# A change to a kernel

A Trainium2 kernel in raw Bass. Each change is traced through the code before it is run; then its result is given, and at the end why.

## The kernel

This version passes the check below. Parts that the changes do not touch are left out, as marked.

~~~python
from contextlib import ExitStack
import concourse.bass as bass
from concourse import mybir
F32 = mybir.dt.float32
BF16 = mybir.dt.bfloat16
I32 = mybir.dt.int32
ALU = mybir.AluOpType
ACT = mybir.ActivationFunctionType
AX = mybir.AxisListType
P = 128
CT = 32
GT = 4
NG = CT // GT
HMAX = 4
# ... lines 15 to 19 left out
PARTS = 3
MG = 7
# ... lines 22 to 31 left out
def program(nc, x, src, dst, layers, ln_w, ln_b, out):
    N, F = x.shape
    E = src.shape[0]
    NB = ceil_div(N, P)
    OT = ceil_div(E, P)
    NC = ceil_div(OT + NB - 1, CT)
    NC += NC % 2
    NT = NC * CT
    TG = ceil_div(NT, P)
    NL = len(layers)
    HS = [lay["att"].shape[0] for lay in layers]
    FS = [h * F for h in HS]
    FP = [max(f, P) for f in FS]
    WR = [FP[l] + HS[l] for l in range(NL)]
    WS = [FS[l] + 2 * HS[l] for l in range(NL)]
    KI = [F] + FS[:-1]
# ... lines 48 to 53 stand in the diff
    LASTN = N - (NB - 1) * P
    NPAD = (OT + 1) * P - E
    W_DMAS = [0]
    for l in range(NL):
        W_DMAS.append(W_DMAS[-1] + 16 * (2 * KC[l] + HS[l]))
    W_DMAS = W_DMAS[1:]
    V_DMAS = 16 * 3
    STARTS = [NB * q // MG for q in range(MG + 1)]
    group_of = [q for q in range(MG) for _ in range(STARTS[q], STARTS[q + 1])]
    with ExitStack() as ctx:
        def sb(name, shape, dt=F32):
            return ctx.enter_context(nc.sbuf_tensor(name, shape, dt))
        def sem(name):
            return ctx.enter_context(nc.semaphore(name))
# ... lines 68 to 74 left out
        table = [dram(f"table{l}", (NB * P, WR[l])) for l in range(NL)]
        ring = sb("ring", [P, 2 * CT * WROW])
        acc = sb("acc", [P, NB, WSUM])
        xr_parts = sb("xr_parts", [P, PARTS, NB, FMAX], BF16)
        s_self = sb("s_self", [P, NB, HMAX])
# ... lines 80 to 84 left out
        ones = sb("ones", [P, P])
# ... lines 86 to 90 left out
        pen_f = sb("pen_f", [P, NC, P], BF16)
        pen_b = sb("pen_b", [P, NC, P], BF16)
        chunk_cont = sb("chunk_cont", [1, NC])
        row_pen_f = sb("row_pen_f", [1, NC, CT], BF16)
        row_pen_b = sb("row_pen_b", [1, NC, CT], BF16)
        heads_pen_f = sb("heads_pen_f", [1, HMAX, CT + 1])
        heads_pen_b = sb("heads_pen_b", [1, HMAX, CT])
        carry_pen_f = sb("carry_pen_f", [1, NC, CT], BF16)
        carry_pen_b = sb("carry_pen_b", [1, NC, CT], BF16)
# ... lines 100 to 104 left out
        weighted = sb("weighted", [P, 2, GT, WSUM])
# ... lines 106 to 112 left out
        prob_e = sb("prob_e", [P, 2, CT, HMAX])
        max_e = sb("max_e", [P, 2, CT, HMAX])
        run_in = sb("run_in", [1, HMAX, CT + 1])
        run_row = sb("run_row", [1, HMAX, CT + 1])
        back_row = sb("back_row", [1, HMAX, CT])
        carry_f = sb("carry_f", [1, HMAX, CT])
        carry_b = sb("carry_b", [1, HMAX, CT])
        boundary = sb("boundary", [1, 2, HMAX])
        first_hot = sb("first_hot", [1, P])
        carry_col = sb("carry_col", [P, 2 + HMAX])
        rescale = sb("rescale", [P, HMAX])
        bias_out = sb("bias_out", [P, FMAX])
        att_hi = sb("att_hi", [P, FMAX])
        att_lo = sb("att_lo", [P, FMAX])
        att_bd = sb("att_bd", [P, 2, HMAX])
        node_mask = sb("node_mask", [P, NB])
# ... lines 129 to 134 stand in the diff
        ps_s = ctx.enter_context(nc.psum_tensor("ps_s", [P, 2, 256], F32))
        ps_m = ctx.enter_context(nc.psum_tensor("ps_m", [P, 512], F32))
        ps_o = ctx.enter_context(nc.psum_tensor("ps_o", [P, 2, 512], F32))
        assert 2 * AREA + 4 * FMAX + 8 * NB * HMAX <= 2 * CT * WROW
        spare = ring[:, 2 * AREA:]
        weights = spare[:, 0:4 * FMAX].rearrange("p (k f) -> p k f", k=2)
        small = spare[:, 4 * FMAX:4 * FMAX + 8 * NB * HMAX].rearrange("p (k n) -> p k n", k=8)
        tmp = relu_z[:, :, :, :, :].rearrange("p a t k e -> p (a t k e)").rearrange("p (k f) -> p k f", f=FMAX)
        assert AREA + 4 * FMAX <= CT * WR[0] and max(WR) == WR[0] and (NC - 1) % 2 == 1
        bias_in, bias_rest = (ring[0:PARTS, AREA + k * 2 * FMAX:AREA + (k + 1) * 2 * FMAX] for k in range(2))
        PM_T, PM_L, PM_F, PM_C, PM_B = 0, P, 2 * P, 3 * P, 3 * P + 2
        PM_PROB, PM_MAX = PM_L, PM_F
# ... lines 147 to 161 left out
        x_room = sem("x_room")
        x_in = sem("x_in")
        att_room = sem("att_room")
        vectors_in = sem("vectors_in")
        weights_in = sem("weights_in")
        att_ready = sem("att_ready")
        bias_ready = sem("bias_ready")
        h_ready = sem("h_ready")
        turned = sem("turned")
        turned_out = sem("turned_out")
# ... lines 172 to 185 stand in the diff
        merge_exp = sem("merge_exp")
        merge_weights = sem("merge_weights")
        self_ready = sem("self_ready")
        stat_ready = sem("stat_ready")
        stat_sum = sem("stat_sum")
        x_again_room = sem("x_again_room")
        root_go = sem("root_go")
        root_done = sem("root_done")
        result_ready = sem("result_ready")
        result_out = sem("result_out")
# ... lines 196 to 208 left out
        columns = sem("columns")
        summed = sem("summed")
        flushed = sem("flushed")
        rescaled = sem("rescaled")
        block = ctx.enter_context(nc.Block())
        def area(which, width):
            o = which * AREA
            return ring[:, o:o + NB * width].rearrange("p (b f) -> p b f", b=NB)
        def turned_in(l):
            return ring[:, AREA:AREA + KC[l] * NB * P].rearrange("p (k n) -> p k n", k=KC[l])
# ... lines 219 to 224 stand in the diff
            v = ring[:, o:o + n]
            return v if dt == F32 else v.bitcast(dt)
        TP = TG * P
        dst_l, dst_f, junk = prep(0, EROW, I32), prep(EROW, EROW), prep(2 * EROW, EROW)
        PR = 3 * EROW
        dst_r, src_r = prep(PR, TP, I32), prep(PR + TP, TP, I32)
        loc_w, valid, key_w, src_w = (prep(PR + k * TP, TP) for k in (2, 3, 4, 5))
        loc_bf = ring[:, PR + 6 * TP:PR + 6 * TP + TP // 2].bitcast(BF16)
        o = PR + 7 * TP
        ge, ged = prep(o, TG * (NB - 1)), prep(o + TG * (NB - 1), TG * (NB - 1))
# ... lines 235 to 242 left out
        key_t = [ring[:, k * NC * P:(k + 1) * NC * P].rearrange("p (c e) -> p c e", c=NC) for k in range(3)]
        o = 3 * NC * P
# ... lines 245 to 247 left out
        def rows(l, x2, t, n):
            s = (x2 * CT + t) * WR[l]
            return ring[:, s:s + n * WR[l]].rearrange("p (t w) -> p t w", t=n)
# ... lines 251 to 256 left out
        def edge_phase(eng, l, run):
            b = l * NC
            for c, scores, softmax, old, new in ((b, True, False, False, False), (b + 1, True, True, False, True)):
                run((None, c), scores, softmax, slots((None, c), old, new))
            for k in range(2, NC):
                run((None, b + k), True, True, slots((None, b + k), True, True))
            for c, scores, softmax, old, new in ((b + NC, False, True, True, True), (b + NC + 1, False, False, True, False)):
# ... lines 264 to 273 left out
        def local(l, c, a, b):
            return lin(shift(c, -l * NC), a, b)
        def at_least(eng, s, value):
            if not isinstance(value, int) or value > 0:
                eng.wait_ge(s, value)
# ... lines 279 to 281 left out
        def _(sp):
# ... lines 283 to 296 left out
            with nc.allow_non_contiguous_dma(reason="one word per tile, once"):
# ... lines 298 to 308 left out
                for j, s in enumerate((0, -1, 1)):
                    view = key_d[P + s:P + s + NT * P].rearrange("(c t e) -> t c e", t=CT, e=P)
                    for h in range(HMAX):
# ... lines 312 to 317 left out
            def load_vectors(l):
                lay = layers[l]
                for q, name in enumerate(("bl", "br")):
                    sp.dma_start(bias_in[:, q * FS[l]:(q + 1) * FS[l]], broadcast(lay[name], PARTS)).then_inc(vectors_in, 16)
                sp.dma_start(att_hi[:, 0:FS[l]], broadcast(lay["att"].rearrange("h f -> (h f)"))).then_inc(vectors_in, 16)
            def load_weights(l):
                lay = layers[l]
                if l > 0:
                    sp.wait_ge(prepared, l * NC * NG)
                for q, name in enumerate(("Wl", "Wr")):
                    for k in range(KC[l]):
                        sp.dma_start(weights[0:KP[l], k, q * FS[l]:(q + 1) * FS[l]],
                                     lay[name][k * P:k * P + KP[l], :]).then_inc(weights_in, 16)
                with nc.allow_non_contiguous_dma(reason="a column of attention weights"):
                    for h in range(HS[l]):
                        a = h * F % P
                        sp.dma_start(att_bd[a:a + F, h * F // P, h:h + 1],
                                     lay["att"][h, :].rearrange("(f o) -> f o", o=1)).then_inc(weights_in, 16)
            def local_destinations(l, c, j):
                at_least(sp, oht_ready, lin(c, NG // 2, j - 1))
                sp.dma_start(locbc[:, j % 2, :],
                             loc_d[bass.ds(local(l, c, CT, j * 2 * GT), 2 * GT), :]
                             .rearrange("t e -> (t e)").rearrange("(o f) -> o f", o=1).partition_broadcast(P)[:, 0, :]
                             ).then_inc(loc_in[j % 2], 16)
            sp.wait_ge(att_room, 1)
            load_vectors(0)
            for l in range(NL):
# ... lines 345 to 351 stand in the diff
                if l == 0:
                    local_destinations(0, (None, 0), 0)
                for c in range(2):
                    for j in range(1, NG // 2 + 1):
                        local_destinations(l, (None, l * NC + c), j)
                for k in range(2, NC):
                    for j in range(1, NG // 2 + 1):
                        local_destinations(l, (None, l * NC + k), j)
                sp.wait_ge(prepared, (l + 1) * NC * NG - NG)
                if l < NL - 1:
                    load_vectors(l + 1)
                sp.dma_start(area(0, WR[l]), table[l].rearrange("(b p) f -> p b f", p=P)).then_inc(table_again, 16)
# ... lines 364 to 369 left out
            sp.dma_start(out[0:(NB - 1) * P, :].rearrange("(b p) f -> p b f", p=P),
                         area(1, F)[:, 0:NB - 1, :]).then_inc(result_out, 16)
            sp.dma_start(out[(NB - 1) * P:N, :], area(1, F)[0:LASTN, NB - 1, :]).then_inc(result_out, 16)
            sp.wait_ge(result_out, 32)
        @block.gpsimd
        def _(pool):
            n = [0]
            def link(ins):
                n[0] += 1
                ins.then_inc(pool_own, 1)
                pool.wait_ge(pool_own, n[0])
# ... lines 381 to 387 left out
            pool.memset(ones[:, :], 1.0)
            pool.memset(ones_rows[:, :], 1.0)
# ... lines 390 to 402 left out
            def gather(l, c, first):
# ... lines 404 to 408 left out
                for g in range(NG):
                    at_least(pool, prepared, lin(c, NG, g + 1 - 2 * NG))
# ... lines 411 to 416 left out
            def node_phase(l):
                fs = FS[l]
                pool.wait_ge(vectors_in, V_DMAS * (l + 1))
                pool.tensor_scalar(att_lo[:, 0:fs], att_hi[:, 0:fs], SLOPE_ATT, None, ALU.mult)
                link(pool.tensor_copy(bias_part[:, 0, 0:2 * fs], bias_in[:, 0:2 * fs]))
                pool.tensor_scalar(att_hi[:, 0:fs], att_hi[:, 0:fs], 1.0 - SLOPE_ATT, None, ALU.mult)
                link(pool.tensor_tensor(bias_rest[:, 0:2 * fs], bias_in[:, 0:2 * fs], bias_part[:, 0, 0:2 * fs], ALU.subtract))
                link(pool.tensor_copy(bias_part[:, 1, 0:2 * fs], bias_rest[:, 0:2 * fs]))
                link(pool.tensor_tensor(bias_rest[:, 0:2 * fs], bias_rest[:, 0:2 * fs], bias_part[:, 1, 0:2 * fs], ALU.subtract))
                pool.tensor_scalar(bias_rest[:, 0:2 * fs], bias_rest[:, 0:2 * fs], ident[0:PARTS, 2:3], None, ALU.mult)
                link(pool.tensor_scalar(bias_part[:, 0, 0:2 * fs], bias_part[:, 0, 0:2 * fs], ident[0:PARTS, 0:1], None, ALU.mult))
# ... lines 428 to 466 stand in the diff
                    gather(l, (None, l * NC + k), False)
            for q in range(MG):
                merge(NL - 1, q)
        @block.scalar
        def _(act):
            def relu(l, c, g):
                v = lin(c, NG, g)
                act.wait_ge(z_ready, lin(c, NG, g + 1))
                at_least(act, scored, lin(c, NG, g - 1))
                nk = FP[l] // P
                act.activation(relu_z[:, g % 2, :, 0:nk, :],
                               ps_z[:, g % 2, :, :].rearrange("p a b -> p (a b)")[:, 0:GT * nk * P]
# ... lines 479 to 483 left out
            def per_edge(l, c):
                act.wait_ge(sm_p, lin(c, SP_, 4))
                for d, o in ((prob_e, PM_PROB), (max_e, PM_MAX)):
                    act.activation(d[:, par(c), :, :], ps_m[:, o:o + P].rearrange("p (h t) -> p t h", h=HMAX),
                                   ACT.Copy).then_inc(sm_a, 1)
            def row_penalties(l, c):
                at_least(act, sm_v, lin(c, SV, 7 - SV))
                for d, v in ((heads_pen_f[:, :, 1:CT + 1], row_pen_f), (heads_pen_b[:, :, :], row_pen_b)):
                    ins = act.activation(d, v[:, bass.ds(local(l, c, 1, 0), 1), :].broadcast_to([1, HMAX, CT]), ACT.Copy)
                ins.then_inc(row_pen, 1)
            def weight_columns(l, c, g):
                h = HS[l]
                w = weighted[:, g % 2, :, :]
                act.wait_ge(sm_a, lin(c, SA, 4))
                at_least(act, summed, lin(c, CT, GT * (g - 1)))
                t = slice(g * GT, (g + 1) * GT)
                act.activation(w[:, :, 0:h * (F + 1)].rearrange("p t (h f) -> p t h f", h=h)[:, :, :, F],
                               prob_e[:, par(c), t, 0:h], ACT.Copy)
                act.activation(w[:, :, h * (F + 1):h * (F + 2)], max_e[:, par(c), t, 0:h],
                               ACT.Copy).then_inc(columns, 1)
# ... lines 504 to 515 left out
                        if soft and g == 4:
                            exponentials(l, shift(c, -1))
                return run
            act.wait_ge(lists_ready, 1)
            for l in range(NL):
                for b in range(NB + 2):
                    if b < NB:
                        act.wait_ge(turned, l * NB + b + 1)
                        act.activation(turned_in(l)[0:KP[l], :, b * P:(b + 1) * P],
                                       ps_z[0:KP[l], b % 4 // 2, b % 2, 0:KC[l] * P].rearrange("p (k n) -> p k n", k=KC[l]),
                                       ACT.Copy).then_inc(turned_out, 1)
# ... lines 527 to 536 stand in the diff
                    ins = act.activation(small[:, k, :], small[:, k, :], ACT.Exp)
                ins.then_inc(merge_exp, 1)
            for q, v in enumerate((tiny[:, 3:4], small[:, 2, 0:NB])):
                act.wait_ge(root_go, q + 1)
                act.activation(y_root(q), v, ACT.Sqrt).then_inc(root_done, 1)
        @block.tensor
        def _(pe):
            pe.wait_ge(const_ready, 2)
            pe.wait_ge(counts_ready, 1)
            pe.matmul(ps_m[:, 0:NB - 1], ones[0:EDIV, :], cnt[0:EDIV, :], start=True, stop=True).then_inc(counts_sum, 1)
            pe.wait_ge(keys_ready, 1)
            for g in range(TG):
                if g >= 2:
                    pe.wait_ge(taken, g - 1)
                for k, w in enumerate((loc_w, src_w)):
                    ins = pe.transpose(ps_o[:, g % 2, k * P:(k + 1) * P], w[:, g * P:(g + 1) * P], ident[:, :])
                ins.then_inc(prep_turned, 1)
            def z_tile(l, c, g, k, blk, scores_of):
                x2, nk = par(c), FP[l] // P
                z = ps_z[:, g % 2, :, :].rearrange("p a b -> p (a b)")
# ... lines 557 to 568 left out
                for q in range(nk):
                    for r in range(PARTS):
                        ins = pe.matmul(zk[q], xr_parts[:, r, bass.ds(blk, 1), q * P:(q + 1) * P].rearrange("p b f -> p (b f)"),
                                        oht[:, g // 2 % 2, (g % 2 * GT + k) * P:(g % 2 * GT + k + 1) * P],
                                        start=False, stop=(r == PARTS - 1 and q == nk - 1))
                if k == GT - 1:
                    ins.then_inc(z_ready, 1)
            def score_tile(l, c, g, k):
                h, nk = HS[l], FP[l] // P
                if k == 0:
                    if g == 0 and not (c[0] is None and c[1] == l * NC):
# ... lines 580 to 582 left out
                for q in range(nk):
                    ins = pe.matmul(s, relu_z[:, g % 2, k, q, :], att_bd[:, q, 0:h], start=(q == 0), stop=(q == nk - 1))
                if k == GT - 1:
                    ins.then_inc(scored, 1)
            def softmax(l, c, step):
                pe.wait_ge(sm_v, lin(c, SV, (1, 3, 12, 18)[step]))
                if step == 0:
                    at_least(pe, sm_a, lin(c, SA, 0))
                    ins = pe.transpose(ps_m[:, PM_T:PM_T + P], score[:, :], ident[:, :])
                elif step == 1:
                    pe.transpose(ps_m[0:1, PM_L:PM_L + P], run_fwd[:, P - 1:P], ident[:, :])
                    ins = pe.transpose(ps_m[0:1, PM_F:PM_F + P], run_bwd[:, 0:1], ident[:, :])
                elif step == 2:
                    for q, v in enumerate((carry_f, carry_b)):
                        pe.matmul(ps_m[:, PM_C + q:PM_C + q + 1], v[:, :, :].rearrange("o h t -> o (h t)"),
                                  ones[0:1, 0:1], start=True, stop=True)
                    ins = pe.matmul(ps_m[:, PM_B:PM_B + HMAX], first_hot[:, :], boundary[:, 1, :], start=True, stop=True)
                else:
                    pe.wait_ge(sm_a, lin(c, SA, 1))
                    pe.transpose(ps_m[:, PM_PROB:PM_PROB + P], prob_t[:, :], ident[:, :])
                    ins = pe.transpose(ps_m[:, PM_MAX:PM_MAX + P], max_last[:, :], ident[:, :])
                ins.then_inc(sm_p, 1)
            def sum_tile(l, c, g, k):
# ... lines 606 to 608 left out
                at_least(pe, flushed, lin(c, CT, g * GT + k - 1))
                pe.matmul(ps_o[:, k % 2, 0:WS[l]], oh[:, g % 2, k, :], weighted[:, g % 2, k, 0:WS[l]],
                          start=True, stop=True).then_inc(summed, 1)
            def run_chunk(l):
                def run(c, scores, soft, plan):
                    for g, _, sums, _ in plan:
# ... lines 615 to 617 left out
                        for k in range(GT):
# ... lines 619 to 622 left out
                            if sums:
                                sum_tile(l, *sums, k)
                        if soft and 0 < g <= SP_:
                            softmax(l, shift(c, -1), g - 1)
                return run
            def total(q):
                pe.wait_ge(stat_ready, q + 1)
                pe.matmul(ps_m[:, q:q + 1], ones[:, :], tiny[:, q:q + 1], start=True, stop=True).then_inc(stat_sum, 1)
            for l in range(NL):
                if l == 0:
                    pe.wait_ge(x_in, 32)
                pe.wait_ge(att_ready, l + 1)
                for b in range(NB + 1):
# ... lines 636 to 642 stand in the diff
                        ins.then_inc(turned, 1)
                    if b == 0:
                        pe.wait_ge(taken, TG)
                        continue
# ... lines 647 to 658 stand in the diff
        @block.vector
        def _(dve):
            n = [0]
            def link(ins):
                n[0] += 1
                ins.then_inc(dve_own, 1)
                dve.wait_ge(dve_own, n[0])
            dve.memset(acc[:, :, :], 0.0)
            dve.memset(run_row[:, :, :], -BIG)
            dve.memset(score[:, :], 0.0)
            dve.memset(heads_pen_f[:, :, :], -BIG)
# ... lines 670 to 675 left out
            dve.sem_inc(h_ready, MG)
            dve.wait_ge(dst_in, 16)
            link(dve.tensor_copy(dst_f[0:EDIV, :], dst_l[0:EDIV, :]))
            for b in range(1, NB):
                link(dve.tensor_scalar(junk[0:EDIV, :], dst_f[0:EDIV, :], float(b * P), None, ALU.is_lt))
                link(dve.tensor_reduce(cnt[0:EDIV, b - 1:b], junk[0:EDIV, :], AX.X, ALU.add))
# ... lines 682 to 689 left out
            link(dve.tensor_tensor_scan(cmod, cdelta, czero, 0.0, ALU.add, ALU.add))
            link(dve.tensor_tensor(cfloor, cfloor, cmod, ALU.add))
# ... lines 692 to 694 left out
            def wide(v):
                return v.unsqueeze(1).broadcast_to([P, TG, NB - 1])
            link(dve.tensor_tensor(ge3, tile_no[:, :].unsqueeze(2).broadcast_to([P, TG, NB - 1]), wide(cfloor), ALU.is_ge))
            link(dve.tensor_tensor(ged3, ge3, wide(cdelta), ALU.mult))
            link(dve.tensor_reduce(blk_f, ge3, AX.X, ALU.add))
            link(dve.tensor_reduce(run_f, ged3, AX.X, ALU.add))
            link(dve.tensor_tensor(run_f, tile_no[:, :], run_f, ALU.subtract))
# ... lines 702 to 707 left out
            link(dve.tensor_tensor(loc3, dst3, blk128.unsqueeze(2).broadcast_to([P, TG, P]), ALU.subtract))
# ... lines 709 to 711 left out
            link(dve.tensor_scalar(key_w, dst_r, 1.0, None, ALU.add))
            link(dve.tensor_tensor(key_w, key_w, valid, ALU.mult))
            link(dve.tensor_scalar(loc_w, loc_w, 1.0, None, ALU.add))
            link(dve.tensor_tensor(loc_w, loc_w, valid, ALU.mult))
            link(dve.tensor_scalar(loc_w, loc_w, -1.0, None, ALU.add))
# ... lines 717 to 725 left out
            dve.wait_ge(keys_in, 16 * (1 + 3 * HMAX + 2))
# ... lines 727 to 732 left out
            def penalty(o, v):
                link(dve.tensor_scalar(o, v, -1.0, BIG, ALU.add, ALU.mult))
# ... lines 735 to 744 left out
            link(dve.tensor_copy(chunk_cont[:, :], cont_before[:, :, 0]))
            dve.sem_inc(lists_ready, 1)
            def node_phase(l):
                hh, fs = HS[l], FS[l]
                if l > 0:
                    merge_weights_of(l - 1)
                    merge(l - 1, 0)
                tab = area(0, WR[l])
                if FP[l] > fs:
                    dve.memset(xr_parts[:, :, :, fs:FP[l]], 0.0)
# ... lines 755 to 791 stand in the diff
                dve.tensor_scalar(oht[:, j % 2, :], locbc[:, j % 2, :], iota_col[:, 0:1], None,
                                  ALU.is_equal).then_inc(oht_ready, 1)
            def softmax(l, c, step):
                def done(k):
                    dve.wait_ge(sm_v, lin(c, SV, k))
                hh = HS[l]
                cl = local(l, c, 1, 0)
                def of_chunk(v):
                    return v[:, bass.ds(cl, 1)]
                def flat(v):
                    return v.rearrange("p c e -> p (c e)")
                turned_score = ps_m[:, PM_T:PM_T + P]
                if step == 0:
                    dve.wait_ge(scored, lin(c, NG, NG))
                    dve.tensor_tensor(score[:, 0:hh * CT].rearrange("p (h t) -> p h t", h=hh),
                                      ps_s[:, par(c), 0:hh * CT].rearrange("p (h t) -> p h t", h=hh),
                                      rows(l, par(c), 0, CT)[:, :, FP[l]:FP[l] + hh].rearrange("p t h -> p h t"),
                                      ALU.add).then_inc(sm_v, 1)
                elif step == 1:
                    dve.wait_ge(sm_p, lin(c, SP_, 1))
                    dve.tensor_tensor_scan(run_fwd[:, :], flat(of_chunk(pen_f)), turned_score, -BIG,
                                           ALU.add, ALU.max).then_inc(sm_v, 1)
                    dve.tensor_tensor_scan(run_bwd[:, ::-1], flat(of_chunk(pen_b)), turned_score[:, ::-1],
                                           -BIG, ALU.add, ALU.max).then_inc(sm_v, 1)
                elif step == 2:
                    dve.wait_ge(sm_p, lin(c, SP_, 2))
                    dve.tensor_copy(run_in[:, :, 1:CT + 1], ps_m[0:1, PM_L:PM_L + P].rearrange("o (h t) -> o h t", h=HMAX)
# ... lines 819 to 822 left out
                    dve.tensor_tensor_scan(run_row[:, :, :].rearrange("o h t -> o (h t)"),
                                           heads_pen_f[:, :, :].rearrange("o h t -> o (h t)"),
                                           run_in[:, :, :].rearrange("o h t -> o (h t)"), -BIG,
                                           ALU.add, ALU.max).then_inc(sm_v, 1)
                    dve.tensor_tensor_scan(back_row[:, :, :].rearrange("o h t -> o (h t)")[:, ::-1],
                                           heads_pen_b[:, :, :].rearrange("o h t -> o (h t)")[:, ::-1],
                                           ps_m[0:1, PM_F:PM_F + P][:, ::-1], -BIG,
                                           ALU.add, ALU.max).then_inc(sm_v, 1)
                    done(6)
                    dve.tensor_tensor(carry_f[:, :, :], run_row[:, :, 0:CT],
                                      of_chunk(carry_pen_f).broadcast_to([1, HMAX, CT]), ALU.add).then_inc(sm_v, 1)
                    done(7)
                    dve.tensor_tensor(carry_b[:, :, 0:CT - 1], back_row[:, :, 1:CT],
                                      of_chunk(carry_pen_b)[:, :, 0:CT - 1].broadcast_to([1, HMAX, CT - 1]),
                                      ALU.add).then_inc(sm_v, 1)
                    dve.tensor_tensor(boundary[:, 0, :], run_in[:, :, 0], back_row[:, :, 0],
                                      ALU.subtract).then_inc(sm_v, 1)
# ... lines 840 to 844 left out
                else:
                    dve.wait_ge(sm_p, lin(c, SP_, 3))
                    dve.tensor_copy(carry_col[:, :], ps_m[:, PM_C:PM_B + HMAX]).then_inc(sm_v, 1)
                    done(13)
                    dve.tensor_tensor_scan(run_fwd[:, :], flat(of_chunk(pen_f)), turned_score, carry_col[:, 0:1],
                                           ALU.add, ALU.max).then_inc(sm_v, 1)
                    dve.tensor_tensor_scan(run_bwd[:, ::-1], flat(of_chunk(pen_b)), turned_score[:, ::-1],
                                           carry_col[:, 1:2], ALU.add, ALU.max).then_inc(sm_v, 1)
# ... lines 853 to 855 left out
                    dve.tensor_tensor(shifted[:, :], turned_score, edge_max[:, :], ALU.subtract).then_inc(sm_v, 1)
                    dve.scalar_tensor_tensor(out=max_last[:, ::-1], in0=flat(of_chunk(pen_b)), scalar=-1.0 / BIG,
                                             in1=edge_max[:, ::-1], op0=ALU.mult, op1=ALU.mult).then_inc(sm_v, 1)
            def one_hot(l, c, g):
                dve.tensor_tensor(oh[:, g % 2, :, :], iota_row[:, :].unsqueeze(1).broadcast_to([P, GT, P]),
                                  loc_e[:, bass.ds(local(l, c, CT, g * GT), GT)].unsqueeze(2).broadcast_to([P, GT, P]),
                                  ALU.is_equal)
            def weigh(l, c, g):
                hh = HS[l]
                dve.wait_ge(sm_a, lin(c, SA, 3))
                dve.tensor_tensor(weighted[:, g % 2, :, 0:hh * (F + 1)].rearrange("p t (h f) -> p t h f", h=hh)[:, :, :, 0:F],
                                  rows(l, par(c), g * GT, GT)[:, :, 0:FS[l]].rearrange("p t (h f) -> p t h f", h=hh),
                                  prob_e[:, par(c), g * GT:(g + 1) * GT, 0:hh].unsqueeze(3).broadcast_to([P, GT, hh, F]),
                                  ALU.mult).then_inc(prepared, 1)
            def flush(l, c, t, blk):
                hh = HS[l]
                if t == 0:
                    a = acc[:, bass.ds(blk, 1), 0:hh * (F + 1)].rearrange("p b (h f) -> p (b h) f", h=hh)
                    at_least(dve, flushed, lin(c, CT, 0))
                    dve.tensor_tensor(a, a, rescale[:, 0:hh].unsqueeze(2).broadcast_to([P, hh, F + 1]),
                                      ALU.mult).then_inc(rescaled, 1)
                    dve.wait_ge(rescaled, lin(c, 1, 1))
                a = acc[:, bass.ds(blk, 1), 0:WS[l]].rearrange("p b f -> p (b f)")
                at_least(dve, flushed, lin(c, CT, t))
                dve.wait_ge(summed, lin(c, CT, t + 1))
                dve.tensor_tensor(a, a, ps_o[:, t % 2, 0:WS[l]], ALU.add).then_inc(flushed, 1)
            def run_chunk(l):
                def run(c, scores, soft, plan):
                    for g, before, sums, ahead in plan:
                        if before and sums:
                            blks = blocks_of(dve, l, sums[0], sums[1] * GT - 1, GT)
                        elif sums:
                            blks = (None,) + blocks_of(dve, l, sums[0], sums[1] * GT, GT - 1)
                        elif before:
                            blks = blocks_of(dve, l, before[0], before[1] * GT + GT - 1, 1)
                        if scores and g == 0 and c[0] is None and c[1] == 0:
                            one_hot_t(l, c, 0)
                        if before:
# ... lines 894 to 900 stand in the diff
                        if ahead:
                            one_hot(l, *ahead)
                        if sums:
                            flush(l, sums[0], sums[1] * GT + 1, blks[2])
                        if ahead:
                            weigh(l, *ahead)
                        if sums:
                            flush(l, sums[0], sums[1] * GT + 2, blks[3])
                return run
            def merge_views(l):
                hh = HS[l]
                def v(k):
                    return small[:, k, :].rearrange("p (b h) -> p b h", b=NB)[:, :, 0:hh]
                return hh, FS[l], v, acc[:, :, 0:hh * (F + 1)].rearrange("p b (h f) -> p b h f", h=hh)
            def merge_weights_of(l):
                hh, fs, v, sums = merge_views(l)
                dve.wait_ge(flushed, (l + 1) * NT)
                l_acc, m_acc, self_ = sums[:, :, :, F], acc[:, :, hh * (F + 1):hh * (F + 2)], s_self[:, :, 0:hh]
                if l == 0 or hh < HMAX:
# ... lines 920 to 922 left out
                link(dve.tensor_tensor(v(0), v(0), m_acc, ALU.add))
                link(dve.tensor_tensor(v(1), v(0), self_, ALU.max))
                dve.tensor_tensor(v(2), v(0), v(1), ALU.subtract)
                link(dve.tensor_tensor(v(3), self_, v(1), ALU.subtract))
                dve.sem_inc(merge_ready, 1)
                dve.wait_ge(merge_exp, l + 1)
                link(dve.tensor_tensor(v(4), l_acc, v(2), ALU.mult))
                link(dve.tensor_tensor(v(4), v(4), v(3), ALU.add))
                link(dve.reciprocal(v(5), v(4)))
                dve.tensor_tensor(v(6), v(2), v(5), ALU.mult)
                link(dve.tensor_tensor(v(7), v(3), v(5), ALU.mult))
                dve.sem_inc(merge_weights, 1)
            def merge(l, q):
                hh, fs, v, sums = merge_views(l)
                b0, b1 = STARTS[q], STARTS[q + 1]
                x_sums = sums[:, b0:b1, :, 0:F]
# ... lines 939 to 950 stand in the diff
            link(dve.memset(att_bd[:, :, :], 0.0))
            dve.sem_inc(att_room, 1)
            for l in range(NL):
                node_phase(l)
                edge_phase(dve, l, run_chunk(l))
            merge_weights_of(NL - 1)
            for q in range(MG):
                merge(NL - 1, q)
            link(dve.memset(x_place[:, NB - 1:NB, :], 0.0))
            dve.sem_inc(x_again_room, 1)
            dve.wait_ge(x_in, 16 * 6)
            h, sq = area(1, F), area(0, F)
            def over_nodes(v):
                return v.unsqueeze(1).broadcast_to([P, NB, F])
            def over_features(v):
                return v.unsqueeze(2).broadcast_to([P, NB, F])
            def total(q, v):
                link(dve.tensor_reduce(small[:, 0, 0:NB], v, AX.X, ALU.add))
                link(dve.tensor_tensor(small[:, 0, 0:NB], small[:, 0, 0:NB], node_mask[:, :], ALU.mult))
                link(dve.tensor_reduce(tiny[:, q:q + 1], small[:, 0, 0:NB], AX.X, ALU.add))
                dve.sem_inc(stat_ready, 1)
                dve.wait_ge(stat_sum, q + 1)
                link(dve.tensor_scalar(tiny[:, 2 + q:3 + q], ps_m[:, q:q + 1], 1.0 / (N * F), None, ALU.mult))
            def inverse_root(y, v, t, q):
# ... lines 975 to 979 left out
                link(dve.tensor_scalar(t, t, -0.5, 1.5, ALU.mult, ALU.add))
                link(dve.tensor_tensor(y, y, t, ALU.mult))
            link(dve.tensor_tensor(h, h, x_place, ALU.add))
            total(0, h)
            link(dve.tensor_scalar(h, h, tiny[:, 2:3], None, ALU.subtract))
            link(dve.tensor_tensor(sq, h, h, ALU.mult))
            total(1, sq)
            link(dve.tensor_scalar(tiny[:, 3:4], tiny[:, 3:4], EPS, None, ALU.add))
# ... lines 988 to 990 left out
            link(dve.tensor_tensor(h, h, over_nodes(lnw[:, 1, :]), ALU.add))
            link(dve.tensor_tensor(h, h, x_place, ALU.add))
            mean, rstd, var = (small[:, k, 0:NB] for k in range(3))
            link(dve.tensor_reduce(mean, h, AX.X, ALU.add))
            link(dve.tensor_scalar(mean, mean, 1.0 / F, None, ALU.mult))
            link(dve.tensor_tensor(h, h, over_features(mean), ALU.subtract))
            link(dve.tensor_tensor(sq, h, h, ALU.mult))
            link(dve.tensor_reduce(rstd, sq, AX.X, ALU.add))
            link(dve.tensor_scalar(var, rstd, 1.0 / F, EPS, ALU.mult, ALU.add))
# ... lines 1000 to 1022 left out
~~~

## The check

Each version is built for the chip and then run in the instruction-level simulator with its race detector on. The run must end, and the outputs must be finite and agree with the reference within bounds. A version can fail by a data race, a semaphore race, a deadlock, NaN or inf, wrong values, a read of memory that it has not written, or a refusal by the build. The simulator fills memory that was never written with NaN and refuses most reads of bytes that still belong to an earlier tile.

## Change 1, to the kernel above

~~~diff
--- before.py
+++ after.py
@@ -48,6 +48,7 @@
     KC = [ceil_div(k, P) for k in KI]
     KP = [min(k, P) for k in KI]
     WROW, WSUM, FMAX = max(WR), max(WS), max(FS)
+    KC_MAX = max(KC)
     AREA = NB * WROW
     EDIV = max(d for d in range(1, P + 1) if E % d == 0)
     EROW = E // EDIV
@@ -129,6 +130,7 @@
         bias_part = sb("bias_part", [PARTS, 2, 2 * FMAX], BF16)
         bias_rows = sb("bias_rows", [PARTS, 2 * FMAX], BF16)
         ones_rows = sb("ones_rows", [PARTS, P], BF16)
+        q_cols = sb("q_cols", [P, 3, HMAX])
         lnw = sb("lnw", [P, 2, F])
         tiny = sb("tiny", [P, 8])
         ps_z = ctx.enter_context(nc.psum_tensor("ps_z", [P, 2, 2, 512], F32))
@@ -172,14 +174,16 @@
         projected = sem("projected")
         parted = sem("parted")
         second = sem("second")
-        q_ready = sem("q_ready")
+        q_product = sem("q_product")
+        q_weights = sem("q_weights")
         rest_ready = sem("rest_ready")
-        q_used = sem("q_used")
+        third = sem("third")
+        z_kept = sem("z_kept")
         taken = sem("taken")
         self_scored = sem("self_scored")
         self_summed = sem("self_summed")
         acc_clear = sem("acc_clear")
-        table_ready = sem("table_ready")
+        q_kept = sem("q_kept")
         table_out = sem("table_out")
         table_again = sem("table_again")
         merge_ready = sem("merge_ready")
@@ -219,6 +223,11 @@
         x_place = acc[:, :, 0:F]
         def layer_in(l, b, k):
             return x_place[:, b, :] if l == 0 else area(0, WR[l - 1])[:, b, k * P:k * P + KP[l]]
+        bias_q = bias_part[0:1, :, :].rearrange("p a b -> p (a b)").bitcast(F32)
+        def rest_of(b, n):
+            return tmp[:, 2 + b % 6, 0:n]
+        def q_place(b):
+            return ps_z[:, b % 4 // 2, b % 2, KC_MAX * P:KC_MAX * P + HMAX]
         def bank(b):
             return (ps_o[:, 0, :], ps_o[:, 1, :], ps_s[:, :, :].rearrange("p a b -> p (a b)"), ps_m[:, :])[b % 4]
         def prep(o, n, dt=F32):
@@ -345,7 +354,7 @@
                 load_weights(l)
                 for q in range(MG):
                     b0, b1 = STARTS[q], STARTS[q + 1]
-                    sp.wait_ge(table_ready, l * MG + q + 1)
+                    sp.wait_ge(z_kept, l * NB + b1)
                     sp.dma_start(table[l][b0 * P:b1 * P, :].rearrange("(b p) f -> p b f", p=P),
                                  area(0, WR[l])[:, b0:b1, :]).then_inc(table_out, 16)
                 sp.dma_start(bias_out[:, 0:FS[l]], broadcast(layers[l]["bias"])).then_inc(bias_ready, 16)
@@ -428,39 +437,40 @@
                 link(pool.tensor_scalar(bias_part[:, 1, 0:2 * fs], bias_part[:, 1, 0:2 * fs], ident[0:PARTS, 1:2], None, ALU.mult))
                 link(pool.tensor_tensor(bias_part[:, 0, 0:2 * fs], bias_part[:, 0, 0:2 * fs], bias_part[:, 1, 0:2 * fs], ALU.add))
                 link(pool.tensor_tensor(bias_rows[:, 0:2 * fs], bias_part[:, 0, 0:2 * fs], bias_rest[:, 0:2 * fs], ALU.add))
+                link(pool.tensor_tensor(bias_q[:, 0:fs], bias_in[0:1, 0:fs], att_lo[0:1, 0:fs], ALU.mult))
                 pool.wait_ge(weights_in, W_DMAS[l])
                 link(pool.tensor_scalar(att_bd[:, :, :], att_bd[:, :, :], 1.0 - SLOPE_ATT, None, ALU.mult))
                 pool.sem_inc(att_ready, 1)
+                for k in range(KC[l]):
+                    ins = pool.tensor_tensor(tmp[0:KP[l], k, 0:fs], weights[0:KP[l], k, 0:fs], att_lo[0:KP[l], 0:fs], ALU.mult)
+                ins.then_inc(q_product, 1)
                 if l > 0:
                     merge(l - 1, 0)
                 for b in range(NB):
                     if l > 0 and b == STARTS[group_of[b]] and group_of[b] + 1 < MG:
                         merge(l - 1, group_of[b] + 1)
-                    if b > 0 and b == STARTS[group_of[b]]:
-                        clear(l, group_of[b] - 1)
-                    pool.wait_ge(parted, l * NB + b + 1)
-                    if l * NB + b >= 2:
-                        pool.wait_ge(q_used, l * NB + b - 1)
-                    pool.tensor_tensor(tmp[:, 3 + b % 2, 0:fs], area(0, WR[l])[:, b, 0:fs], att_lo[:, 0:fs],
-                                       ALU.mult).then_inc(q_ready, 1)
-                clear(l, MG - 1)
-            def clear(l, q):
-                pool.wait_ge(turned, l * NB + STARTS[q + 1])
-                pool.memset(acc[:, STARTS[q]:STARTS[q + 1], :], 0.0).then_inc(acc_clear, 1)
+                    pool.wait_ge(second, l * NB + b + 1)
+                    pool.tensor_tensor(xr_parts[:, 2, b, 0:fs], rest_of(b, fs), xr_parts[:, 1, b, 0:fs],
+                                       ALU.subtract).then_inc(third, 1)
             def merge(l, q):
                 hh = HS[l]
                 if q == 0:
                     pool.wait_ge(table_again, 16 * (l + 1))
                     pool.wait_ge(merge_weights, l + 1)
+                    pool.wait_ge(bias_ready, 16 * (l + 1))
                 b0, b1 = STARTS[q], STARTS[q + 1]
-                xs = area(0, WR[l])[:, b0:b1, 0:FS[l]].rearrange("p b (h f) -> p b h f", h=hh)
+                y = area(0, WR[l])[:, b0:b1, 0:FS[l]]
+                xs = y.rearrange("p b (h f) -> p b h f", h=hh)
                 w = small[:, 7, :].rearrange("p (b h) -> p b h", b=NB)[:, b0:b1, 0:hh]
-                pool.tensor_tensor(xs, xs, w.unsqueeze(3).broadcast_to([P, b1 - b0, hh, F]), ALU.mult).then_inc(self_ready, 1)
+                link(pool.tensor_tensor(xs, xs, w.unsqueeze(3).broadcast_to([P, b1 - b0, hh, F]), ALU.mult))
+                pool.tensor_tensor(y, y, bias_out[:, 0:FS[l]].unsqueeze(1).broadcast_to([P, b1 - b0, FS[l]]),
+                                   ALU.add).then_inc(self_ready, 1)
             for l in range(NL):
                 if l == 0:
                     pool.wait_ge(lists_ready, 1)
                 node_phase(l)
                 pool.wait_ge(table_out, 16 * MG * (l + 1))
+                pool.wait_ge(q_kept, l + 1)
                 for c in range(2):
                     gather(l, (None, l * NC + c), l == 0)
                 for k in range(2, NC):
@@ -527,10 +537,11 @@
                     if b >= 1 and b <= NB:
                         act.wait_ge(projected, l * NB + b)
                         act.activation(area(0, WR[l])[:, b - 1, 0:FS[l]], bank(b - 1)[:, 0:FS[l]], ACT.Copy)
+                        act.activation(area(0, WR[l])[:, b - 1, FP[l]:FP[l] + HS[l]], q_place(b - 1)[:, 0:HS[l]], ACT.Copy)
                         act.activation(xr_parts[:, 0, b - 1, 0:FS[l]], bank(b - 1)[:, FS[l]:2 * FS[l]], ACT.Copy).then_inc(parted, 1)
                     if b >= 2:
                         act.wait_ge(rest_ready, l * NB + b - 1)
-                        act.activation(xr_parts[:, 1, b - 2, 0:FS[l]], tmp[:, 5 + (b - 2) % 3, 0:FS[l]], ACT.Copy).then_inc(second, 1)
+                        act.activation(xr_parts[:, 1, b - 2, 0:FS[l]], rest_of(b - 2, FS[l]), ACT.Copy).then_inc(second, 1)
                 edge_phase(act, l, run_chunk(l))
                 act.wait_ge(merge_ready, l + 1)
                 for k in (2, 3):
@@ -636,7 +647,8 @@
                     if b < NB:
                         if b == STARTS[group_of[b]]:
                             pe.wait_ge(h_ready, l * MG + group_of[b] + 1)
-                        at_least(pe, turned_out, l * NB + b - 3 if b >= 4 else 0)
+                        if b >= 4:
+                            pe.wait_ge(parted, l * NB + b - 3)
                         for k in range(KC[l]):
                             ins = pe.transpose(ps_z[0:KP[l], b % 4 // 2, b % 2, k * P:(k + 1) * P],
                                                layer_in(l, b, k), ident[:, :])
@@ -647,12 +659,20 @@
                     a = b - 1
                     pe.wait_ge(turned_out, l * NB + a + 1)
                     if a >= 4:
-                        pe.wait_ge(rest_ready, l * NB + a - 3)
+                        pe.wait_ge(z_kept, l * NB + a - 3)
                     z = bank(a)[:, 0:2 * FS[l]]
                     for k in range(KC[l]):
                         pe.matmul(z, turned_in(l)[0:KP[l], k, a * P:(a + 1) * P],
                                   weights[0:KP[l], k, 0:2 * FS[l]], start=(k == 0), stop=False)
-                    pe.matmul(z, ones_rows[:, :], bias_rows[:, 0:2 * FS[l]], start=False, stop=True).then_inc(projected, 1)
+                    pe.matmul(z, ones_rows[:, :], bias_rows[:, 0:2 * FS[l]], start=False, stop=True)
+                    if a == 0:
+                        pe.wait_ge(q_weights, l + 1)
+                    for k in range(KC[l]):
+                        pe.matmul(q_place(a)[:, 0:HS[l]], turned_in(l)[0:KP[l], k, a * P:(a + 1) * P],
+                                  q_cols[0:KP[l], k, 0:HS[l]], start=(k == 0), stop=False)
+                    pe.matmul(q_place(a)[:, 0:HS[l]], ones[0:1, :], q_cols[0:1, 2, 0:HS[l]], start=False, stop=True
+                              ).then_inc(projected, 1)
+                pe.wait_ge(third, (l + 1) * NB)
                 edge_phase(pe, l, run_chunk(l))
             total(0)
             total(1)
@@ -755,37 +775,38 @@
                 dve.wait_ge(att_ready, l + 1)
                 def heads(v):
                     return v.rearrange("p (h f) -> p h f", h=hh)
-                for b in range(NB + 1):
-                    z, rest = tmp[:, b % 3, 0:fs], tmp[:, 5 + b % 3, 0:fs]
-                    if l > 0 and b < NB and b == STARTS[group_of[b]] and group_of[b] + 1 < MG:
+                dve.wait_ge(q_product, l + 1)
+                for k in range(KC[l]):
+                    dve.tensor_reduce(q_cols[0:KP[l], k, 0:hh], heads(tmp[0:KP[l], k, 0:fs]), AX.X, ALU.add)
+                dve.tensor_reduce(q_cols[0:1, 2, 0:hh], heads(bias_q[:, 0:fs]), AX.X, ALU.add).then_inc(q_weights, 1)
+                for b in range(NB):
+                    if l > 0 and b == STARTS[group_of[b]] and group_of[b] + 1 < MG:
                         merge(l - 1, group_of[b] + 1)
-                    if b < NB:
-                        xr = bank(b)[:, fs:2 * fs]
-                        dve.wait_ge(parted, l * NB + b + 1)
-                        if FP[l] > fs:
-                            dve.memset(tab[:, b, fs:FP[l]], 0.0)
-                        dve.tensor_tensor(z, tab[:, b, 0:fs], xr, ALU.add)
-                        dve.tensor_tensor(rest, xr, xr_parts[:, 0, b, 0:fs], ALU.subtract).then_inc(rest_ready, 1)
-                    if b > 0:
-                        a = b - 1
-                        dve.wait_ge(q_ready, l * NB + a + 1)
-                        dve.tensor_reduce(tab[:, a, FP[l]:FP[l] + hh], heads(tmp[:, 3 + a % 2, 0:fs]), AX.X, ALU.add)
-                        dve.wait_ge(second, l * NB + a + 1)
-                        dve.tensor_tensor(xr_parts[:, 2, a, 0:fs], tmp[:, 5 + a % 3, 0:fs], xr_parts[:, 1, a, 0:fs],
-                                          ALU.subtract).then_inc(q_used, 1)
-                        dve.wait_ge(self_scored, l * NB + a + 1)
-                        dve.tensor_reduce(s_self[:, a, 0:hh], heads(tmp[:, a % 3, 0:fs]), AX.X, ALU.add).then_inc(self_summed, 1)
-                    if b < NB:
-                        dve.wait_ge(rest_ready, l * NB + b + 1)
-                        dve.scalar_tensor_tensor(out=z, in0=z, scalar=0.0, in1=att_hi[:, 0:fs], op0=ALU.max,
-                                                 op1=ALU.mult).then_inc(self_scored, 1)
-                    if b > 0:
-                        if a == STARTS[group_of[a] + 1] - 1:
-                            dve.wait_ge(self_summed, l * NB + a + 1)
-                            g = slice(STARTS[group_of[a]], a + 1)
-                            dve.tensor_tensor(s_self[:, g, 0:hh], s_self[:, g, 0:hh], tab[:, g, FP[l]:FP[l] + hh],
-                                              ALU.add).then_inc(table_ready, 1)
-                dve.wait_ge(acc_clear, (l + 1) * MG)
+                    xr = bank(b)[:, fs:2 * fs]
+                    dve.wait_ge(parted, l * NB + b + 1)
+                    if b >= 6:
+                        dve.wait_ge(third, l * NB + b - 5)
+                    dve.tensor_tensor(rest_of(b, fs), xr, xr_parts[:, 0, b, 0:fs], ALU.subtract).then_inc(rest_ready, 1)
+                    if FP[l] > fs:
+                        dve.memset(tab[:, b, fs:FP[l]], 0.0)
+                    dve.tensor_tensor(acc[:, b, 0:fs], tab[:, b, 0:fs], xr, ALU.add).then_inc(z_kept, 1)
+                dve.tensor_copy(s_self[:, :, 0:hh], tab[:, :, FP[l]:FP[l] + hh]).then_inc(q_kept, 1)
+            def self_scores(l, q):
+                hh, fs = HS[l], FS[l]
+                b0, b1 = STARTS[q], STARTS[q + 1]
+                z = acc[:, b0:b1, 0:fs]
+                part = weighted[:, 0, 0, 0:(b1 - b0) * hh].rearrange("p (b h) -> p b h", h=hh)
+                if q == 0:
+                    dve.wait_ge(z_kept, (l + 1) * NB)
+                    dve.wait_ge(q_kept, l + 1)
+                dve.scalar_tensor_tensor(out=z, in0=z, scalar=0.0,
+                                         in1=att_hi[:, 0:fs].unsqueeze(1).broadcast_to([P, b1 - b0, fs]),
+                                         op0=ALU.max, op1=ALU.mult).then_inc(self_scored, 1)
+                dve.wait_ge(self_scored, l * MG + q + 1)
+                dve.tensor_reduce(part, z.rearrange("p b (h f) -> p b h f", h=hh), AX.X, ALU.add).then_inc(self_summed, 1)
+                dve.wait_ge(self_summed, l * MG + q + 1)
+                dve.tensor_tensor(s_self[:, b0:b1, 0:hh], s_self[:, b0:b1, 0:hh], part, ALU.add)
+                dve.memset(acc[:, b0:b1, :], 0.0).then_inc(acc_clear, 1)
             def one_hot_t(l, c, j):
                 dve.wait_ge(loc_in[j % 2], lin(c, 32, 16 * (j // 2 + 1)))
                 at_least(dve, z_ready, lin(c, NG, 2 * j - 2))
@@ -894,7 +915,11 @@
                             flush(l, before[0], before[1] * GT + GT - 1, blks[0])
                         if soft and 0 < g <= 4:
                             softmax(l, shift(c, -1), g - 1)
+                        if c == (None, l * NC) and g < MG:
+                            self_scores(l, g)
                         if sums:
+                            if c == (None, l * NC + 1) and sums[1] == 0:
+                                dve.wait_ge(acc_clear, (l + 1) * MG)
                             flush(l, sums[0], sums[1] * GT, blks[1])
                         if scores and g % 2 == 1:
                             one_hot_t(l, c, g // 2 + 1)
@@ -939,12 +964,9 @@
                 y = area(0, WR[l])[:, b0:b1, 0:fs]
                 xs = y.rearrange("p b (h f) -> p b h f", h=hh)
                 h = y if l < NL - 1 else area(1, F)[:, b0:b1, :]
-                if q == 0:
-                    dve.wait_ge(bias_ready, 16 * (l + 1))
                 link(dve.tensor_tensor(x_sums, x_sums, v(6)[:, b0:b1, :].unsqueeze(3).broadcast_to([P, b1 - b0, hh, F]), ALU.mult))
                 dve.wait_ge(self_ready, l * MG + q + 1)
                 link(dve.tensor_tensor(xs, x_sums, xs, ALU.add))
-                link(dve.tensor_tensor(y, y, bias_out[:, 0:fs].unsqueeze(1).broadcast_to([P, b1 - b0, fs]), ALU.add))
                 link(dve.scalar_tensor_tensor(out=h, in0=y, scalar=SLOPE_OUT, in1=y, op0=ALU.mult, op1=ALU.max))
                 if l < NL - 1:
                     dve.sem_inc(h_ready, 1)
~~~

### Trace

1. The diff, in order.
- `KC_MAX`, and SBUF `q_cols` [P, 3, HMAX] (48 B per partition).
- Semaphores: `q_ready`, `q_used` and `table_ready` go; `q_product`, `q_weights`, `third`, `z_kept` and `q_kept` come.
- Views: `bias_q` over `bias_part`, `rest_of` over `tmp` rows 2..7, `q_place` in the `ps_z` banks.
- SP: table stores wait on `z_kept`.
- Pool: `bias_q`, the products in `tmp` rows 0 and 1, the third part of xr, the bias add in `merge`; the clears go.
- ACT: copies q to the table; `second` reads `rest_of`.
- PE: waits on `parted`, `z_kept`, `q_weights`, `third`; new q matmuls.
- DVE: reduces the weights to `q_cols`, keeps z in `acc`, runs `self_scores` in chunk 0, loses its bias add.

2. Algebra of q. The old code reduced `xl * att_lo` per head. The new one reduces `weights * att_lo` and `bias_in * att_lo`, then multiplies by x. Columns 0:fs are `Wl` and `bl`, the xl half in both. The bias row is `q_cols[0:1, 2, ...]`, multiplied by `ones[0:1, :]`. Index 2 is free if KC is at most 2, which `weights` with k=2 requires. Equal up to rounding.

3. Is `bias_q` safe over `bias_part`? Row 0 holds 4*FMAX bf16, so 2*FMAX fp32, and fs fit. The last reader of `bias_part` is the linked add into `bias_rows`. `bias_in` itself is never scaled. ACT later puts `turned_in` over those ring bytes, but `turned` needs PE past `att_ready`, which follows the linked product. Closed.

4. Do the `tmp` rows collide? With FMAX=256, `relu_z` gives 2*4*2*128/256 = 8 rows, and the old code reached row 7. Products use rows 0 and 1, `rest_of` rows 2..7. For l=1 Pool writes after `weights_in`, whose loads follow `prepared >= l*NC*NG`; those depend on the softmax of every chunk, hence on all `scored`, so PE has read `relu_z`. At b=6 DVE reuses row 2 after `third >= l*NB+1`, Pool's read of block 0. Closed.

5. `q_cols`: DVE waits `q_product >= l+1`, reduces, and increments `q_weights` on the last; PE waits at a=0. Pool issues the products before `merge(l-1, 0)`, while DVE passes its own merge 0 first and waits for `self_ready`. Pool reaches that merge without needing `q_weights`, so there is no cycle.

6. PSUM. `q_place(a)` is at columns 256..259 when KC_MAX=2, in the bank that held the transposes of block a. PE writes it after `turned_out >= l*NB+a+1`, so ACT's read is over. Its `start=True` clears bits over the bank; the Trainium skill says on PSUM that data stays, and the z group is in another bank. ACT reads q after `projected`. Block 4 returns to bank 0 after `parted >= l*NB+1`, incremented behind the q read; block NB-1 waits `parted >= l*NB+NB-4`. Closed.

7. `bank(a)`: its readers are ACT twice, then DVE's rest and z. PE at a=4 waits `z_kept >= l*NB+1`, the last reader of block 0. At the end `third` alone covers only `rest_ready`, leaving DVE's final z read possibly open. Could a score matmul enter `ps_s` then? Scores need relu, relu needs `z_ready`, and z needs gathered rows. Pool gathers after `table_out >= 16*MG*(l+1)`, and those stores wait on `z_kept`. The beginning of `z_tile` is left out, but the xr matmuls have `start=False`, so another term comes first. Score follows gather, therefore z_kept.

8. Is `acc` free when z goes in? For l=0 it holds x. PE transposes block b before `projected`, then `parted`, then DVE's write of block b alone. For l=1 it holds the old sums. DVE merges group 0 and 1 before block 0, and at the first block of group g merges g+1. Every `x_sums` read of a block is linked before its z write. `merge_weights_of` has read l and m already. Closed.

9. Table bytes: ACT writes 0:FS and FP:FP+HS, DVE writes the gap before its `z_kept` instruction. ACT's two copies precede the incrementing one on its FIFO queue. With WR[1] <= WR[0], block b-1 of the new layout ends at b*WR[1], never above an old block that PE still has to transpose. SP waiting `l*NB+b1` covers all. `q_kept` holds back gathers until DVE has copied q. Closed.

10. A cycle through `second`? Take l=1, s the first block of group g+1. DVE waits for `self_ready` of group g+2. Pool posts it after `third` for block s-1, which needs `second` for s-1. ACT gives this at iteration s+1, after `turned` for block s+1 and `projected` for block s. PE's transpose of s+1 needs `h_ready` of its group. If groups had one block, that would be g+2 and a cycle. N is not printed. At NB=16 `STARTS` is 0,2,4,6,9,11,13,16, so sizes are at least 2 and s+1 stays in g+1, merged at the start of g. For NB >= 14 there is no cycle. The asserts around the ring permit about 28 blocks, and seven groups suggest a count well above 13, but this is the one open dependence on the input.

11. Other backpressure: PE transposing b needs block b-4 parted, ACT iteration b-3, which in turn needs transposes only to b-3. DVE block b needs `third` of b-6, reached through ACT iteration b-4. Both look backward. First trip: b=0 waits only `parted`. Last: ACT runs b=NB+1 for `second` of NB-1. Closed.

12. `self_scores`: chunk 0 scores every group, so g=0..6 covers MG=7. At q=0 it waits all `z_kept` and `q_kept`. STT, reduce and add are separated by `self_scored` and `self_summed` at l*MG+q+1. The Trainium skill warns that DRAIN does not protect a same-engine read after write; these waits do. `part` is a few floats of `weighted[:, 0, 0]`; ACT's columns arrive only after the softmax of chunk 0, whose DVE steps come in chunk 1. Old PE reads ended with `flushed`. The zero memset follows the reduce wait. The first flush waits `acc_clear >= (l+1)*MG`; the body of `slots` is left out, but softmax at g=1..4 of chunk 1 places group 0's sums later in that run. `att_hi` is reloaded only near the layer's end.

13. Third part: Pool reads `rest_of` and part 1 after `second`, writes part 2 in SBUF, and PE waits `third >= (l+1)*NB`. Pool touches no PSUM in any new line.

14. Bias in Pool's `merge`: it waits `bias_ready >= 16*(l+1)`, links the multiply, then adds. The next layer's bias load follows the last group's `z_kept`, which follows DVE's last merge and `self_ready`. Bias is added once; `y` then takes the slope as before.

15. Weighing: no certain fault. The riskiest access is the z kept in `acc` over x and old sums, closed by DVE's `parted` wait and the linked merges. The remaining doubt is step 10 with very small groups, and the unprinted `z_tile` and `slots`. The forecast is that it passes.

Verdict before the run: it passes the check (chance of passing: 82 in 100).

### Result

The version passed the check. It also gave the right result on a Trainium2 chip.

## Why change 1 passed

A near version failed with a data race:

~~~text
RaceCondition: Single-core race (core 0)
WRITE(ring) without proper synchronization with prior op READ(ring) which is Pool instruction #45, but this WRITE is only synchronized with Pool instructions through #43.
Prior Instruction I-1136 :  PL TensorTensor out=[dt.float32@relu_z_set+512:[[2048, 1], [1, 256]]] in=[dt.float32@ring_set+6500:[[16640, 1], [1, 256]], dt.float32@att_lo_set:[[256, 1], [1, 256]]] op=AluOpType.mult  update:S[q_product]++1
Current Instruction I-13468 : ACT Activation wait:S[turned]>=1 out=[dt.float32@ring_set+6500:[[16640, 64], [1, 128]]] in=[dt.float32@ps_z_set:[[2048, 64], [1, 128]], 0, 1, 0] func=ActivationFunctionType.Copy  update:S[turned_out]++1
~~~

From that version to this one (the hunks that bear on the fault; 2 others are left out):

~~~diff
--- before.py
+++ after.py
@@ -224,6 +224,7 @@
         def layer_in(l, b, k):
             return x_place[:, b, :] if l == 0 else area(0, WR[l - 1])[:, b, k * P:k * P + KP[l]]
+        bias_q = bias_part[0:1, :, :].rearrange("p a b -> p (a b)").bitcast(F32)
         def rest_of(b, n):
-            return tmp[:, 3 + b % 5, 0:n]
+            return tmp[:, 2 + b % 6, 0:n]
         def q_place(b):
             return ps_z[:, b % 4 // 2, b % 2, KC_MAX * P:KC_MAX * P + HMAX]
@@ -437,10 +438,11 @@
                 link(pool.tensor_tensor(bias_part[:, 0, 0:2 * fs], bias_part[:, 0, 0:2 * fs], bias_part[:, 1, 0:2 * fs], ALU.add))
                 link(pool.tensor_tensor(bias_rows[:, 0:2 * fs], bias_part[:, 0, 0:2 * fs], bias_rest[:, 0:2 * fs], ALU.add))
+                link(pool.tensor_tensor(bias_q[:, 0:fs], bias_in[0:1, 0:fs], att_lo[0:1, 0:fs], ALU.mult))
                 pool.wait_ge(weights_in, W_DMAS[l])
                 link(pool.tensor_scalar(att_bd[:, :, :], att_bd[:, :, :], 1.0 - SLOPE_ATT, None, ALU.mult))
                 pool.sem_inc(att_ready, 1)
                 for k in range(KC[l]):
-                    pool.tensor_tensor(tmp[0:KP[l], k, 0:fs], weights[0:KP[l], k, 0:fs], att_lo[0:KP[l], 0:fs], ALU.mult)
-                pool.tensor_tensor(tmp[0:1, 2, 0:fs], bias_in[0:1, 0:fs], att_lo[0:1, 0:fs], ALU.mult).then_inc(q_product, 1)
+                    ins = pool.tensor_tensor(tmp[0:KP[l], k, 0:fs], weights[0:KP[l], k, 0:fs], att_lo[0:KP[l], 0:fs], ALU.mult)
+                ins.then_inc(q_product, 1)
                 if l > 0:
                     merge(l - 1, 0)
@@ -776,5 +779,5 @@
                 for k in range(KC[l]):
                     dve.tensor_reduce(q_cols[0:KP[l], k, 0:hh], heads(tmp[0:KP[l], k, 0:fs]), AX.X, ALU.add)
-                dve.tensor_reduce(q_cols[0:1, 2, 0:hh], heads(tmp[0:1, 2, 0:fs]), AX.X, ALU.add).then_inc(q_weights, 1)
+                dve.tensor_reduce(q_cols[0:1, 2, 0:hh], heads(bias_q[:, 0:fs]), AX.X, ALU.add).then_inc(q_weights, 1)
                 for b in range(NB):
                     if l > 0 and b == STARTS[group_of[b]] and group_of[b] + 1 < MG:
~~~

The easiest place to break was the bias term of q. Pool reads `bias_in` in the ring, and ACT later writes `turned_in` over the same bytes.

In the near version that read was `pool.tensor_tensor(tmp[0:1, 2, 0:fs], bias_in[0:1, 0:fs], ...)`, issued after `pool.sem_inc(att_ready, 1)`. Before it transposes, PE waits for `att_ready` but for no later Pool increment, and ACT writes after `turned`. The message shows the result: the ACT write at `ring_set+6500` is synchronized with Pool through #43, while the read is #45. Its output at `relu_z_set+512` is row 2 of `tmp`, so the pair is certain.

The passing version computes `link(pool.tensor_tensor(bias_q[:, 0:fs], bias_in[0:1, 0:fs], att_lo[0:1, 0:fs], ALU.mult))` before `att_ready`. The link waits for its completion, so `att_ready`, `turned` and the ACT write all follow the read. The product now lies in `bias_part`, whose last use as bf16 is the linked add into `bias_rows`; DVE reads it after `q_product`.

The deciding rule comes from the message together with the code: a write needs a semaphore path from the completion of another engine's earlier read of the same bytes. `q_product` came after the read but lay on no path to that ACT write. The near version was not run on a chip.

The trace in hindsight. The forecast was right. Step 3 decided it: the linked product stands before `att_ready`, so `turned_in` cannot overtake the read.

Step 11 is false where it says "b=0 waits only `parted`". In layer 1, DVE at b=0 first runs `merge(l - 1, group_of[b] + 1)`, that is group 1, which waits on `self_ready`. It does no harm.

Step 10's doubt is settled. The message gives AREA 6500 and WROW 16640 / 64 = 260, hence NB = 25 and `STARTS` 0, 3, 7, 10, 14, 17, 21, 25. No group has fewer than three blocks. Step 13 leaves out that the `third` wait also guards `rest_of`, which overlays `relu_z`. Steps 7 and 12 leaned on left-out parts of `z_tile` and `slots`; the pass supports both.

To carry over. When a product is added that reads a buffer whose bytes another engine will reuse, check that the read has completed before the semaphore increment that lets the reuse chain start, not merely before some later increment on its own engine.
